# A change to a kernel

A Trainium2 kernel in raw Bass. Each change is traced through the code before it is run; then its result is given, and at the end why.

## The kernel

This version passes the check below. Parts that the changes do not touch are left out, as marked.

~~~python
import math
from contextlib import ExitStack
import concourse.bass as bass
from concourse import mybir
F32 = mybir.dt.float32
F32R = mybir.dt.float32r
U32 = mybir.dt.uint32
I32 = mybir.dt.int32
ACT = mybir.ActivationFunctionType
ALU = mybir.AluOpType
X = mybir.AxisListType.X
P = 128
NQ = 512
E = 512
NK = 8192
H = 16
D = E // H
ET = E // P
QT = NQ // P
HG = P // D
NG = H // HG
# ... lines 22 to 24 left out
CH = 512
# ... lines 26 to 38 left out
ROWS = NX * CAP
ROW = E + 1 + NX
SPILL = ROWS + 2 * NQ
# ... lines 42 to 83 left out
def stream_idle(nc, pe, idle, bank, count):
    pe.wait_ge(idle.made, 1)
    for _ in range(count):
        nc.tensor.matmul(bank, idle.tile[:, 0:P], idle.tile[:, :], start=True, stop=True)
def norm_transpose(nc, pe, xn, ident, banks, ready, turned):
    for t in range(QT):
        pe.wait_ge(ready, t + 1)
        for d in range(ET):
            last = nc.tensor.transpose(banks[t][:, d * P:(d + 1) * P], xn[:, t, d * P:(d + 1) * P],
                                       ident[:, :])
# ... lines 94 to 98 left out
def make_identity(nc, pool, ident, zeroed, made):
    nc.gpsimd.memset(ident[:, :], 0.0).then_inc(zeroed, 1)
    pool.wait_ge(zeroed, 1)
    nc.gpsimd.affine_select(out=ident[:, :], in_=ident[:, :], compare_op=ALU.not_equal, fill=1.0,
                            base=0, pattern=[[-1, P]], channel_multiplier=1).then_inc(made, 1)
def split_chunk_high(nc, act, a, n, i, b, parts=1):
    act.wait_ge(a.c_loaded[b], 16 * (i + 1))
    nc.scalar.activation(a.c_hi[b][:, :, :], a.c[b][:, :, :], ACT.Copy).then_inc(a.c_hi_ready, parts)
def split_chunk_low(nc, dve, a, n, b, parts=1):
# ... lines 108 to 116 stand in the diff
    wq_hi, wq_lo = (sb(f"pq_wq_{n}", [P, ET, E], F32R) for n in ("hi", "lo"))
    xt_hi, xt_lo = (sb(f"pq_xt_{n}", [P, ET, NQ], F32R) for n in ("hi", "lo"))
    w = sb("pq_w", [P, ET, 2 * E])
    q_hi, q_lo = a.q_hi, a.q_lo
    stats = sb("pq_stats", [P, QT, 6])
# ... lines 122 to 125 left out
    var_ready, root_ready = map(sem, ("pq_var_ready", "pq_root_ready"))
    turn = [ctx.enter_context(nc.psum_tensor(f"{u}pq_turn{d}", [P, NQ], F32)) for d in range(ET)]
    proj = [ctx.enter_context(nc.psum_tensor(f"{u}pq_proj{g}", [P, NQ], F32)) for g in range(NG)]
    w_loaded, chain, normed, turned, xt_ready = map(sem, (
        "pq_w_loaded", "pq_chain", "pq_normed", "pq_turned", "pq_xt_ready"))
    projected, hi_ready, lo_ready, zeroed, ident_made, kv_loaded, w_hi_ready, w_lo_ready = map(sem, (
        "pq_projected", "pq_hi_ready", "pq_lo_ready", "pq_zeroed", "pq_ident_made", "pq_kv_loaded",
        "pq_w_hi_ready", "pq_w_lo_ready"))
    x_loaded = [sem(f"pq_x_loaded{t}") for t in range(QT)]
    wq_hi_ready, wq_lo_ready, xt_lo_ready = map(sem, ("pq_wq_hi_ready", "pq_wq_lo_ready", "pq_xt_lo_ready"))
    with opened() as block:
        @block.sync
        def _(sp):
            for t in range(QT):
                sp.dma_start(x_sb[:, t, :], x_dram.rearrange("a (t p) e -> p (a t) e", p=P)[:, t, :]).then_inc(x_loaded[t], 16)
            sp.dma_start(wq[:, :, :], w_in[:, 0:E].rearrange("(t p) f -> p t f", p=P)).then_inc(w_loaded, 16)
            sp.dma_start(bq[:, :], b_cols[:, 0:NG]).then_inc(w_loaded, 16)
            sp.dma_start(w[:, :, :], w_in[:, E:3 * E].rearrange("(t p) f -> p t f", p=P)).then_inc(kv_loaded, 16)
            sp.dma_start(a.bk[:, :], b_cols[:, NG:2 * NG]).then_inc(a.biases, 16)
            for g in range(NG):
                sp.dma_start(a.bv[:, g:g + 1], b_in[2 * E + g * P:2 * E + (g + 1) * P].rearrange("(p a) -> p a", a=1)).then_inc(a.biases, 16)
            for b in range(len(a.c)):
                sp.dma_start(a.c[b][:, :, :], c_dram.rearrange("(t p) n -> p t n", p=P)[:, :, b * CH:(b + 1) * CH]
                             ).then_inc(a.c_loaded[b], 16)
        @block.gpsimd
        def _(pool):
            if idle is not None:
                nc.gpsimd.memset(idle.tile[:, :], 1.0).then_inc(idle.made, 1)
            make_identity(nc, pool, ident, zeroed, ident_made)
        @block.vector
        def _(dve):
            norm_vector(nc, dve, x_sb, xn, stats, mv, var, root, rstd, chain, var_ready, root_ready, normed, x_loaded)
# ... lines 158 to 168 left out
            for g in range(NG):
                if g == 1:
                    split_chunk_low(nc, dve, a, 0, 0, parts)
                dve.wait_ge(hi_ready, g + 1)
                nc.vector.scalar_tensor_tensor(q_lo[:, g, :], proj[g][:, :], bq[:, g:g + 1], q_hi[:, g, :].bitcast(F32),
                                               ALU.add, ALU.subtract).then_inc(lo_ready, 1)
        @block.tensor
        def _(pe):
            if idle is not None:
                stream_idle(nc, pe, idle, proj[NG - 1][:, :], 24)
            pe.wait_ge(ident_made, 1)
            norm_transpose(nc, pe, xn, ident, turn, normed, turned)
            pe.wait_ge(xt_ready, QT)
            for g in range(NG):
                for a, (lhs, rhs) in enumerate(((wq_hi, xt_hi), (wq_lo, xt_hi), (wq_hi, xt_lo))):
                    if g == 0 and a == 1:
                        pe.wait_ge(wq_lo_ready, 1)
                    if g == 0 and a == 2:
                        pe.wait_ge(xt_lo_ready, QT)
                    for d in range(ET):
                        last = nc.tensor.matmul(proj[g][:, :], lhs[:, d, g * P:(g + 1) * P], rhs[:, d, :],
                                                start=(a == 0 and d == 0), stop=(a == 2 and d == ET - 1))
                last.then_inc(projected, 1)
        @block.scalar
        def _(act):
            norm_scalar(nc, act, var, root, var_ready, root_ready)
            act.wait_ge(w_loaded, 32)
            nc.scalar.activation(wq_hi[:, :, :], wq[:, :, :], ACT.Copy).then_inc(wq_hi_ready, 1)
            for t in range(QT):
                act.wait_ge(turned, t + 1)
                nc.scalar.activation(of_tile(xt_hi, t), turned_tile(turn, t), ACT.Copy).then_inc(xt_ready, 1)
            act.wait_ge(kv_loaded, 16)
            for d in range(ET):
                nc.scalar.activation(a.w_hi[:, d, :], w[:, d, :], ACT.Copy).then_inc(w_hi_ready, 1)
            for g in range(NG):
                if g == 1:
                    split_chunk_high(nc, act, a, 0, 0, 0, parts)
# ... lines 206 to 212 stand in the diff
    STEPS = NG * KT
    DOUBLES = STEPS // 2
    w_hi, w_lo, bk, c, c_loaded = a.w_hi, a.w_lo, a.bk, a.c[0], a.c_loaded[0]
    a.c_hi.append(sb("c_hi1", [P, ET, CH], F32R))
    a.c_lo.append(sb("c_lo1", [P, ET, CH], F32R))
# ... lines 218 to 222 left out
    o = ctx.enter_context(nc.psum_tensor("as_o", [P, NQ], F32))
    proj = ctx.enter_context(nc.psum_tensor("as_proj", [P, CH], F32))
    s_ready = [sem(f"s_ready{r}") for r in range(SR)]
    p_ready, p_used, p_summed = ([sem(f"p_{n}{r}") for r in range(PR)] for n in ("ready", "used", "summed"))
    v_done, v_ready, k_done, k_hi_ready, k_lo_ready, o_added = map(sem, (
        "v_done", "v_ready", "k_done", "k_hi_ready", "k_lo_ready", "o_added"))
    zeros, blank_meta = sb("zeros", [P, E]), sb("blank_meta", [P, ROWS // P, 1 + NX])
    blank_set, blank_numbered = map(sem, ("blank_set", "blank_numbered"))
# ... lines 231 to 237 stand in the diff
    def splits_of(n, j):
        if n == 0 and j < ET - 1:
            return [(1, d) for d in ((0, 1), (2,), (3,))[j]]
        if j == 0:
            return [(n + 1, ET - 1)] if n + 1 < NCH else []
        first = DOUBLES - ET + 1
        return [(n + 2, j - first)] if j >= first and n + 2 < NCH else []
    def slot(n, step, pair):
        use = 2 * (STEPS * n + step) + pair
        return use % SR, use // SR
    def exped(n, step, pair):
# ... lines 249 to 255 stand in the diff
                sp.wait_ge(c_lo_ready, ET * m)
                sp.dma_start(c[:, :, :], c_dram.rearrange("(t p) n -> p t n", p=P)[:, :, bass.ds(m * CH, CH)]).then_inc(c_loaded, 16)
            load_chunk(1)
            sp.wait_ge(blank_set, 2)
            sp.wait_ge(blank_numbered, 1)
            for t in range(ROWS // P):
                sp.dma_start(slots_dram[t * P:(t + 1) * P, 0:E], zeros[:, :]).then_inc(blanked, 16)
                sp.dma_start(acc_dram[NQ + t * P:NQ + (t + 1) * P, :], zeros[:, :]).then_inc(blanked, 16)
            sp.dma_start(slots_dram[0:ROWS, E:ROW].rearrange("(t p) f -> p t f", p=P), blank_meta[:, :, :]).then_inc(blanked, 16)
# ... lines 265 to 267 left out
            for to, src in zip(late, late_dram):
                sp.dma_start(to, src).then_inc(a.late_loaded, 16)
            sp.wait_ge(a.late_loaded, 16 * len(late))
            sp.wait_ge(blanked, 16 * (2 * ROWS // P + 1))
        @block.gpsimd
        def _(pool):
            nc.gpsimd.memset(zeros[:, :], 0.0).then_inc(blank_set, 1)
            nc.gpsimd.memset(blank_meta[:, :, :], 0.0).then_inc(blank_set, 1)
            pool.wait_ge(blank_set, 2)
            nc.gpsimd.iota(blank_meta[:, :, 0:1].bitcast(I32), pattern=[[P, ROWS // P], [0, 1]], base=NQ,
                           channel_multiplier=1).then_inc(blank_numbered, 1)
            for m in range(1, NCH):
                b = m % 2
                for d in range(ET):
                    pool.wait_ge(c_hi_ready, ET * m + d + 1)
                    nc.gpsimd.tensor_tensor(c_lo[b][:, d, :], c[:, d, :], c_hi[b][:, d, :].bitcast(F32),
                                            ALU.subtract).then_inc(c_lo_ready, 1)
        @block.tensor
        def _(pe):
            def bank_kept(n, j):
                earlier = [(n, k) for k in range(j)] + [(n - 1, k) for k in range(DOUBLES)]
                m, kind, i = output_of(*max(at for at in earlier if at[0] >= 0 and output_of(*at))) if n + j else FIRST[-1]
                if kind == "v":
                    pe.wait_ge(v_ready, KT * m + i + 1)
                else:
                    pe.wait_ge(k_lo_ready, NG * m + i + 1)
            def project(m, kind, i, bank):
# ... lines 295 to 301 left out
                for part, (lhs, rhs) in enumerate(products):
                    for d in range(ET):
# ... lines 304 to 307 left out
                        last = nc.tensor.matmul(bank, left, right, start=(part == 0 and d == 0),
                                                stop=(part == 2 and d == ET - 1))
                last.then_inc(v_done if kind == "v" else k_done, 1)
            def scores(n, step):
                g, t = step // KT, step % KT
# ... lines 313 to 319 stand in the diff
                        m, rest = before // (2 * STEPS), before % (2 * STEPS)
                        pe.wait_ge(p_ready[rest // 2 % PR], exped(m, rest // 2, rest % 2))
                for part, (keys, queries) in enumerate(((k_hi, q_hi), (k_lo, q_hi), (k_hi, q_lo))):
                    for j in range(HG):
                        rows, r = slice(j * D, (j + 1) * D), slot(n, step, j // 2)[0]
                        last = nc.tensor.matmul(s[r][:, j % 2 * NQ:(j % 2 + 1) * NQ], keys[rows, g, t * P:(t + 1) * P],
                                                queries[rows, g, :], start=(part == 0), stop=(part == 2))
                        if part == 2 and j % 2 == 1:
                            last.then_inc(s_ready[r], 1)
            def outputs(n, step):
# ... lines 330 to 336 stand in the diff
                    feats = slice(g * P + j * D, g * P + (j + 1) * D)
                    last = nc.tensor.matmul(o[j * D:(j + 1) * D, :], v[b][:, t, feats], p[step % PR][:, j * NQ:(j + 1) * NQ],
                                            start=(t == 0), stop=(t == KT - 1))
                last.then_inc(p_used[step % PR], 1)
            def outputs_behind(n, step):
                if step >= 0:
                    outputs(n, step)
                elif n > 0:
                    outputs(n - 1, step + STEPS)
            for output, bank in zip(FIRST, first_banks):
                project(*output, bank)
            for n in range(NCH):
                for j in range(DOUBLES):
                    scores(n, 2 * j)
                    if output_of(n, j):
                        bank_kept(n, j)
                        project(*output_of(n, j), proj[:, :])
                    else:
# ... lines 355 to 359 left out
            for step in (STEPS - 2, STEPS - 1):
                outputs(NCH - 1, step)
        @block.scalar
        def _(act):
            def keep(m, kind, i, bank):
                b = m % 2
                if kind == "v":
# ... lines 367 to 369 left out
                    nc.scalar.activation(v[b][:, i, :], bank, ACT.Copy).then_inc(v_ready, 1)
                else:
                    act.wait_ge(k_done, NG * m + i + 1)
                    nc.scalar.activation(k_hi[:, i, :], bank, ACT.Identity, bias=bk[:, i:i + 1]).then_inc(k_hi_ready, 1)
# ... lines 374 to 379 left out
            def exps(n, step):
                wait_reuse(act, p_used[step % PR], turn(n, step) - 1)
                wait_reuse(act, p_summed[step % PR], turn(n, step) - 1)
                for pair in range(2):
                    r, before = slot(n, step, pair)
                    act.wait_ge(s_ready[r], before + 1)
                    nc.scalar.activation(p[step % PR][:, pair * 2 * NQ:(pair + 1) * 2 * NQ], s[r][:, :], ACT.Exp,
                                         scale=SCALE).then_inc(p_ready[step % PR], 1)
# ... lines 388 to 399 left out
        def _(dve):
# ... lines 401 to 404 left out
            def add_probabilities(n, step):
                g, t = step // KT, step % KT
                sums = p_sum[:, g * (HG * NQ):(g + 1) * (HG * NQ)]
                dve.wait_ge(p_ready[step % PR], exped(n, step, 1))
                if n == 0 and t == 0:
                    nc.vector.tensor_copy(sums, p[step % PR][:, :]).then_inc(p_summed[step % PR], 1)
                else:
                    if t > 0:
                        dve.wait_ge(p_summed[(step - 1) % PR], turn(n, step - 1))
                    nc.vector.tensor_tensor(sums, sums, p[step % PR][:, :], ALU.add).then_inc(p_summed[step % PR], 1)
            def add_outputs(n, g):
                dve.wait_ge(o_done, NG * n + g + 1)
                if n == 0:
                    nc.vector.tensor_copy(o_acc[:, g, :], o[:, :]).then_inc(o_added, 1)
                else:
                    nc.vector.tensor_tensor(o_acc[:, g, :], o_acc[:, g, :], o[:, :], ALU.add).then_inc(o_added, 1)
# ... lines 421 to 439 left out
def cross_output(nc, ctx, opened, u, wo, bo, bv, o_acc, p_sum, x_sb, good):
    sb = lambda n, s, d=F32: ctx.enter_context(nc.sbuf_tensor(u + n, s, d))
    sem = lambda n: ctx.enter_context(nc.semaphore(u + n))
# ... lines 443 to 459 left out
    with opened() as block:
        @block.gpsimd
        def _(pool):
            nc.gpsimd.memset(ones[:, :], 1.0).then_inc(ones_set, 1)
# ... lines 464 to 485 left out
        def _(act):
            act.wait_ge(ones_set, 1)
            nc.scalar.activation(table_loader[:, :], ones[:, 0:1], ACT.Ln).then_inc(loaded_table, 1)
            for g in range(NG):
                act.wait_ge(totalled, g + 1)
                nc.scalar.activation(log[:, g, :], total[g][:, :], ACT.Ln).then_inc(logged, 1)
            for g in range(NG):
                act.wait_ge(logged, g + 1)
                nc.scalar.activation(guess[:, g, :], log[:, g, :], ACT.Exp, scale=-1.0).then_inc(guessed, 1)
        @block.vector
        def _(dve):
# ... lines 497 to 511 left out
            for t in range(QT):
                dve.wait_ge(bias_added, 1)
                nc.vector.tensor_tensor(x_sb[:, t, :], x_sb[:, t, :], bo_all[:, :], ALU.add).then_inc(biased, 1)
# ... lines 515 to 519 left out
            for t in range(QT):
                dve.wait_ge(projected, t + 1)
                dve.wait_ge(biased, t + 1)
                nc.vector.tensor_tensor(x_sb[:, t, :], x_sb[:, t, :], out[t][:, :], ALU.add).then_inc(added, 1)
def self_attention(nc, ctx, opened, u, wv, bv, wo, bo, ident, x_sb, prefetch, idle):
    sb = lambda n, s, d=F32: ctx.enter_context(nc.sbuf_tensor(u + n, s, d))
    sem = lambda n: ctx.enter_context(nc.semaphore(u + n))
# ... lines 527 to 536 left out
    proj = [ctx.enter_context(nc.psum_tensor(f"{u}sa_proj{d}", [P, NQ], F32)) for d in range(ET)]
    chain, normed, turned, xt_ready, v_done, v_ready, biased, projected, added = map(sem, (
# ... lines 539 to 542 left out
    with opened() as block:
        if prefetch:
            @block.sync
            def _(sp):
                prefetch(sp)
        @block.tensor
        def _(pe):
# ... lines 550 to 564 left out
            for f in range(ET):
                pe.wait_ge(v_ready, f + 1)
# ... lines 567 to 573 left out
        def _(act):
            nc.scalar.activation(wv_hi[:, :, :], wv[:, :, :], ACT.Copy).then_inc(w_hi_ready, 1)
            norm_scalar(nc, act, var, root, var_ready, root_ready)
            nc.scalar.activation(wo_hi[:, :, :], wo[:, :, :], ACT.Copy).then_inc(w_hi_ready, 1)
            for t in range(QT):
                act.wait_ge(turned, t + 1)
                nc.scalar.activation(of_tile(xt_hi, t), turned_tile(turn, t), ACT.Copy).then_inc(xt_ready, 1)
            for f in range(ET):
                act.wait_ge(v_done, f + 1)
                nc.scalar.activation(vt_hi[:, f, :], proj[f][:, :], ACT.Identity, bias=bv[:, f:f + 1]).then_inc(vt_hi_ready, 1)
        @block.vector
        def _(dve):
# ... lines 586 to 596 left out
            for f in range(ET):
                dve.wait_ge(vt_hi_ready, f + 1)
                nc.vector.scalar_tensor_tensor(vt_lo[:, f, :], proj[f][:, :], bv[:, f:f + 1], vt_hi[:, f, :].bitcast(F32),
                                               ALU.add, ALU.subtract).then_inc(v_ready, 1)
            for t in range(QT):
                dve.wait_ge(normed, t + 1)
                nc.vector.tensor_tensor(x_sb[:, t, :], x_sb[:, t, :], bo[:, :], ALU.add).then_inc(biased, 1)
            for t in range(QT):
                dve.wait_ge(projected, t + 1)
                dve.wait_ge(biased, t + 1)
                nc.vector.tensor_tensor(x_sb[:, t, :], x_sb[:, t, :], turn[t][:, :], ALU.add).then_inc(added, 1)
def route(nc, ctx, opened, u, w_gate, b_out, ident, x_sb, r, good, idle):
    retired = list(nc.released_uncleared_semaphores) if good is not None else []
    sb = lambda n, s, d=F32: ctx.enter_context(nc.sbuf_tensor(u + n, s, d))
    sem = lambda n: ctx.enter_context(nc.semaphore(u + n))
# ... lines 612 to 619 left out
    before = sb("ro_before", [P, P])
# ... lines 621 to 628 left out
    first, second = r.chosen[:, 0, :, :], r.chosen[:, 1, :, :]
# ... lines 630 to 642 left out
    weights_turned, combine_t_ready, ranked, hi_ready, lo_ready, done = map(sem, (
        "ro_weights_turned", "ro_combine_t_ready", "ro_ranked", "ro_hi_ready", "ro_lo_ready", "ro_done"))
    with opened() as block:
        @block.sync
        def _(sp):
            sp.dma_start(wg[:, :, :], w_gate.rearrange("(t p) e -> p t e", p=P)).then_inc(small, 16)
            sp.dma_start(r.bo[:, :], b_out).then_inc(small, 16)
        @block.gpsimd
        def _(pool):
            for first in (n for n in retired if n - 1 not in retired):
                end = next(n for n in range(first, first + len(retired) + 1) if n not in retired)
                nc.gpsimd.sem_clear(range(first, end))
# ... lines 655 to 671 left out
            for t in range(QT):
                pool.wait_ge(hi_ready, 1)
                nc.gpsimd.tensor_tensor(r.x_lo[:, t, :], xn[:, t, :], r.x_hi[:, t, :].bitcast(F32), ALU.subtract).then_inc(lo_ready, 1)
# ... lines 675 to 707 left out
        def _(act):
            norm_scalar(nc, act, var, root, var_ready, root_ready)
            for t in range(QT):
                act.wait_ge(turned, t + 1)
                nc.scalar.activation(of_tile(xt, t), turned_tile(turn, t), ACT.Copy).then_inc(xt_ready, 1)
            act.wait_ge(gated, 1)
            nc.scalar.activation(gate_t[:, :], gate_rows[0:NX, :], ACT.Copy).then_inc(gate_kept, 1)
            nc.scalar.activation(r.x_hi[:, :, :], xn[:, :, :], ACT.Copy).then_inc(hi_ready, 1)
            act.wait_ge(gap_ready, 1)
            nc.scalar.activation(ratio[:, :], gap[:, :], ACT.Exp).then_inc(ratio_ready, 1)
            act.wait_ge(weights_turned, 1)
            nc.scalar.activation(r.combine_t[:, :], turned_weights[:, :], ACT.Copy).then_inc(combine_t_ready, 1)
        @block.vector
        def _(dve):
# ... lines 722 to 740 left out
            nc.vector.tensor_tensor(r.mask[:, 0:QT, :], first[:, :, :], second[:, :, :], ALU.add).then_inc(masked, 1)
# ... lines 742 to 764 left out
class ExpertInputs:
# ... lines 766 to 771 left out
    def name_semaphores(self, nc, ctx):
        sem = lambda n: ctx.enter_context(nc.semaphore(f"{self.u}ei_{n}"))
# ... lines 774 to 784 left out
    def load_first(self, sp, w_in, b_in, w_out):
        sp.dma_start(self.b_hidden[:, :, :], b_in).then_inc(self.biases, 16)
# ... lines 787 to 789 left out
def send_to_experts(nc, ctx, opened, w_in, b_in, w_out, ident, x_sb, out_dram, r, inputs, slots_dram, acc_dram, sent, meta_loaded, landed,
                    last_loaded, idle):
    sb = lambda n, s, d=F32: ctx.enter_context(nc.sbuf_tensor(f"se_{n}", s, d))
    sem = lambda n: ctx.enter_context(nc.semaphore(f"se_{n}"))
# ... lines 794 to 814 left out
    parts = sb("parts", [P, E])
# ... lines 816 to 833 left out
    with opened() as block:
        @block.sync
        def _(sp):
            def load_tokens(e):
                sp.dma_start(tokens[:, :], slots_dram[bass.ds(e * CAP, P), 0:E]).then_inc(tokens_loaded, 16)
                sp.dma_start(tail_tokens[:, :], slots_dram[bass.ds(e * CAP + P, D), 0:E]).then_inc(tokens_loaded, 16)
            def expert(e, last):
                first = isinstance(e, int) and e == 0
                for mc in range(NMC):
                    n = NMC * e + mc
                    if mc == 1 and first:
                        for t in range(QT):
                            sp.wait_ge(x_stands, t + 1)
                            sp.dma_start(acc_dram[t * P:(t + 1) * P, :], x_sb[:, t, :]).then_inc(x_stored, 16)
# ... lines 848 to 860 left out
            sp.dma_start(out_rows, acc_dram[0:NQ, :]).then_inc(r.stored, 16)
        @block.gpsimd
        def _(pool):
# ... lines 864 to 871 left out
            for e in range(NX):
                nc.gpsimd.dma_start(meta[:, :], slots_dram[e * CAP:e * CAP + P, E:ROW]).then_inc(meta_loaded, 16)
                nc.gpsimd.dma_start(tail_meta[:, :], slots_dram[e * CAP + P:(e + 1) * CAP, E:ROW]).then_inc(meta_loaded, 16)
# ... lines 875 to 896 left out
        def _(pe):
# ... lines 898 to 940 left out
            def turn_hidden(e, mc):
# ... lines 942 to 948 left out
                nc.tensor.transpose(ht[:, 1, 0:P], tail_pre[:, :], ident[:, :]).then_inc(h_turned, 1)
# ... lines 950 to 980 left out
            def join_parts(e):
                pe.wait_ge(parts_ready, e + 1)
                nc.tensor.matmul(tp[0:D, :], joins[:, :], parts[:, :], start=True, stop=True).then_inc(joined, 1)
            def expert(e, last):
                first = isinstance(e, int) and e == 0
# ... lines 986 to 1049 left out
        def _(dve):
# ... lines 1051 to 1074 left out
            def keep_rows(e, index):
                dve.wait_ge(y_done, NMC * index)
                wait_reuse(dve, joined, e)
                nc.vector.tensor_copy(parts[:, :], tp[:, :]).then_inc(parts_ready, 1)
# ... lines 1079 to 1093 left out
            def expert(e, last):
                first = isinstance(e, int) and e == 0
# ... lines 1096 to 1098 left out
                for mc in range(NMC):
# ... lines 1100 to 1110 left out
                    if mc == 0 and first:
                        dve.wait_ge(biased, 1)
                        for t in range(QT):
                            nc.vector.tensor_tensor(x_sb[:, t, :], x_sb[:, t, :], bias_banks[t], ALU.add).then_inc(x_stands, 1)
# ... lines 1115 to 1125 left out
            def keep_last():
                dve.wait_ge(tail_done, 1)
                wait_reuse(dve, joined, NX - 1)
                nc.vector.tensor_copy(parts[:, :], tp[:, :]).then_inc(parts_ready, 1)
# ... lines 1130 to 1148 left out
            nc.vector.tensor_reduce(joins[:, :], ident[:, :].rearrange("p (i j) -> p j i", j=D), X, ALU.add).then_inc(joins_made, 1)
# ... lines 1150 to 1152 left out
class Stage:
    def __init__(self, nc):
        self.retired = list(nc.released_uncleared_semaphores)
        self.programs = {}
# ... lines 1157 to 1162 left out
    def sync(self, program):
        self.programs["sync"] = program
    def gpsimd(self, program):
        self.programs["gpsimd"] = program
    def vector(self, program):
        self.programs["vector"] = program
    def tensor(self, program):
# ... lines 1170 to 1175 stand in the diff
        eng.sem_inc(met, 1)
        eng.wait_ge(met, 5 * times)
    def run(eng, name):
        experts.programs[name](eng)
        flag = eng.value_load(again[:, :], min_val=0, max_val=1)
        with eng.If(flag > 0):
# ... lines 1182 to 1184 left out
            for k, stage in enumerate(stages):
                if name == "gpsimd":
                    for first in (n for n in stage.retired if n - 1 not in stage.retired):
                        end = next(n for n in range(first, first + len(stage.retired) + 1) if n not in stage.retired)
                        nc.gpsimd.sem_clear(range(first, end))
                meet(eng, 2 * k + 1)
                if name in stage.programs:
                    stage.programs[name](eng)
                meet(eng, 2 * k + 2)
    with nc.Block() as block:
        @block.sync
        def _(sp):
            run(sp, "sync")
            sp.wait_ge(stored, 16)
            sp.wait_ge(landed, 2 * 16 * NX)
        @block.gpsimd
        def _(pool):
            run(pool, "gpsimd")
        @block.vector
        def _(dve):
            run(dve, "vector")
        @block.tensor
        def _(pe):
            run(pe, "tensor")
        @block.scalar
        def _(act):
            run(act, "scalar")
def any_stream(nc, ctx, opened, c_dram, k_hi_dram, k_lo_dram, v_dram, q_stack, a):
    sb = lambda n, s, d=F32: ctx.enter_context(nc.sbuf_tensor("any_" + n, s, d))
    sem = lambda n: ctx.enter_context(nc.semaphore("any_" + n))
# ... lines 1215 to 1224 left out
    k_hi_ready, k_lo_ready, v_ready = map(sem, ("sc_k_hi_ready", "sc_k_lo_ready", "sc_v_ready"))
# ... lines 1226 to 1230 left out
    with opened() as block:
        @block.sync
        def _(sp):
            def pair(i, last):
                for b in range(2):
# ... lines 1236 to 1243 left out
                    sp.wait_ge(v_ready, KT * (n + 1))
# ... lines 1245 to 1255 left out
        def _(dve):
            dve.wait_ge(a.biases, 16 * (1 + NG))
            def pair(i, last):
                for b in range(2):
# ... lines 1260 to 1268 left out
                    for t in range(KT):
                        dve.wait_ge(v_done, KT * n + t + 1)
                        nc.vector.tensor_copy(v[b][:, t, :], vp[t][:, :]).then_inc(v_ready, 1)
            rolled(dve, PAIRS, pair)
        @block.tensor
        def _(pe):
            def pair(i, last):
                for b in range(2):
# ... lines 1277 to 1285 left out
                    wait_reuse(pe, v_ready, KT * n)
# ... lines 1287 to 1294 left out
        def _(act):
            act.wait_ge(a.biases, 16 * (1 + NG))
            def pair(i, last):
                for b in range(2):
                    n = 2 * i + b
                    if not (last and b == 1):
                        wait_reuse(act, v_done, KT * n)
                        split_chunk_high(nc, act, a, n + 1, i + b, 1 - b)
                    wait_reuse(act, stored[b], STORES * i)
                    for g in range(NG):
                        act.wait_ge(k_done, NG * n + g + 1)
                        nc.scalar.activation(k_hi[b][:, g, :], kp[g][:, :], ACT.Identity,
                                             bias=bk[:, g:g + 1]).then_inc(k_hi_ready, 1)
            rolled(act, PAIRS, pair)
def any_maxima(nc, ctx, opened, k_hi_dram, k_lo_dram, ident, q_stack):
    sb = lambda n, s, d=F32: ctx.enter_context(nc.sbuf_tensor(n, s, d))
    sem = lambda n: ctx.enter_context(nc.semaphore(n))
# ... lines 1312 to 1329 left out
    with opened() as block:
        @block.sync
        def _(sp):
            def pair(i, last):
                for b in range(2):
                    h = 2 * i + b
                    rows = bass.ds(h * D, D)
                    wait_reuse(sp, head_reduced[b], i)
                    sp.dma_start(q[b][:, :].bitcast(F32),
                                 q_stack[0:3 * D, bass.ds(h * NQ, NQ)].bitcast(F32)).then_inc(loaded[b], 16)
                    sp.dma_start(k[b][0:D, :].bitcast(F32), k_hi_dram[rows, :]).then_inc(loaded[b], 16)
                    sp.dma_start(k[b][D:2 * D, :].bitcast(F32), k_lo_dram[rows, :]).then_inc(loaded[b], 16)
                    sp.dma_start(k[b][2 * D:3 * D, :].bitcast(F32), k_hi_dram[rows, :]).then_inc(loaded[b], 16)
            rolled(sp, H // 2, pair)
            sp.wait_ge(row_ready, 1)
            sp.dma_start(q_stack[3 * D:QROWS, :].bitcast(F32), minus_row[:, :].bitcast(F32)).then_inc(placed, 16)
            sp.wait_ge(placed, 16)
        @block.tensor
        def _(pe):
            def pair(i, last):
                for b in range(2):
                    h = 2 * i + b
                    pe.wait_ge(loaded[b], LOADS * (i + 1))
                    for u in range(UNITS):
                        kb, qt, r = u // QT, u % QT, u % 2
                        wait_reuse(pe, reduced[r], PER * h + u // 2)
                        for n in range(KB // 512):
                            cols = slice(kb * KB + n * 512, kb * KB + (n + 1) * 512)
                            last = nc.tensor.matmul(s[r][:, n * 512:(n + 1) * 512], q[b][:, qt * P:(qt + 1) * P],
                                                    k[b][:, cols], start=True, stop=True)
                        last.then_inc(scored[r], 1)
            rolled(pe, H // 2, pair)
            pe.wait_ge(negated, H)
            nc.tensor.transpose(s[0][0:H * QT, 0:P], minus_max[:, :], ident[:, :]).then_inc(turned, 1)
        @block.vector
        def _(dve):
            with dve.Fori(0, H // 2) as i:
                for b in range(2):
                    h = 2 * i + b
                    for u in range(UNITS):
                        kb, qt, r = u // QT, u % QT, u % 2
                        dve.wait_ge(scored[r], PER * h + u // 2 + 1)
                        nc.vector.reduce_max(block_max[b][:, qt, kb:kb + 1], s[r][:, :], X).then_inc(reduced[r], 1)
                    for r in range(2):
                        dve.wait_ge(reduced[r], PER * (h + 1))
                    nc.vector.reduce_max(head_max[b][:, :], block_max[b][:, :, :], X).then_inc(head_reduced[b], 1)
                    dve.wait_ge(head_reduced[b], i + 1)
                    nc.vector.tensor_scalar(minus_max[:, bass.ds(h * QT, QT)], head_max[b][:, :], -1.0, None,
                                            ALU.mult).then_inc(negated, 1)
        @block.scalar
        def _(act):
            act.wait_ge(turned, 1)
            nc.scalar.activation(minus_row[:, :], s[0][0:H * QT, 0:P], ACT.Copy).then_inc(row_ready, 1)
# ... lines 1383 to 1389 left out
def any_attend(nc, ctx, opened, k_hi_dram, k_lo_dram, v_dram, q_stack, o_acc, p_sum, late, late_dram):
    sb = lambda n, s, d=F32: ctx.enter_context(nc.sbuf_tensor(n, s, d))
    sem = lambda n: ctx.enter_context(nc.semaphore(n))
# ... lines 1393 to 1422 left out
    with opened() as block:
        @block.gpsimd
        def _(pool):
            for c in range(CB):
                wait_reuse(pool, ones_set, c)
                nc.gpsimd.memset(k[c][3 * D:QROWS, :, :].bitcast(F32), 1.0).then_inc(ones_set, 1)
            pool.wait_ge(ones_set, CB)
            nc.gpsimd.memset(p_sum[:, :], 0.0).then_inc(zeroed, 1)
            pool.wait_ge(zeroed, 1)
            nc.gpsimd.memset(o_acc[:, :, :], 0.0).then_inc(zeroed, 1)
        @block.sync
        def _(sp):
            def iteration(it, last):
                for c in range(CB):
                    end = (c + 1) * KT - 1
                    wait_reuse(sp, p_used[end % PR], used(it, end) - TPR)
                    any_keys(sp, k, v, loaded, c, it // PER_GROUP, it % PER_GROUP * CB + c, k_hi_dram, k_lo_dram, v_dram)
            for to, src in zip(late, late_dram):
                sp.dma_start(to, src).then_inc(late_loaded, 16)
            rolled(sp, ITERS, iteration)
            sp.wait_ge(late_loaded, 16 * len(late))
# ... lines 1444 to 1482 left out
        def _(act):
            def iteration(it, last):
                for u in range(2 * TILES):
                    t, pair = u // 2, u % 2
                    if pair == 0:
                        wait_reuse(act, p_used[t % PR], used(it, t) - 1)
                        wait_reuse(act, p_summed[t % PR], summed(it, t) - 1)
                    act.wait_ge(s_ready[u % SR], s_uses[u % SR] * it + u // SR + 1)
                    nc.scalar.activation(p[t % PR][:, pair * 2 * NQ:(pair + 1) * 2 * NQ], s[u % SR][:, :], ACT.Exp,
                                         scale=SCALE).then_inc(p_ready[t % PR], 1)
            rolled(act, ITERS, iteration)
        @block.vector
        def _(dve):
            dve.wait_ge(zeroed, 2)
            def iteration(it, last):
                g = it // PER_GROUP
                sums = p_sum[:, bass.ds(g * (HG * NQ), HG * NQ)]
                for t in range(TILES):
                    wait_reuse(dve, p_summed[(t - 1) % PR], summed(it, t - 1))
                    dve.wait_ge(p_ready[t % PR], exped(it, 2 * t + 1))
                    nc.vector.tensor_tensor(sums, sums, p[t % PR][:, :], ALU.add).then_inc(p_summed[t % PR], 1)
                dve.wait_ge(o_done, used(it, TILES - 1))
                wait_reuse(dve, o_added, it)
                nc.vector.tensor_tensor(o_acc[:, bass.ds(g, 1), :], o_acc[:, bass.ds(g, 1), :],
                                        o[:, :].rearrange("p (a q) -> p a q", a=1), ALU.add).then_inc(o_added, 1)
            rolled(dve, ITERS, iteration)
def any_experts(nc, ctx, opened, w_in, b_in, w_out, ident, x_sb, out_dram, r, inputs):
    u = "any_ex_"
    sb = lambda n, s, d=F32: ctx.enter_context(nc.sbuf_tensor(u + n, s, d))
    sem = lambda n: ctx.enter_context(nc.semaphore(u + n))
# ... lines 1513 to 1543 left out
    with opened() as block:
        @block.sync
        def _(sp):
# ... lines 1547 to 1558 left out
            for t in range(QT):
                sp.wait_ge(x_stands, QT * STEPS + t + 1)
                sp.dma_start(out_view[:, t, :], x_sb[:, t, :]).then_inc(r.stored, 16)
            sp.wait_ge(r.stored, 16 * QT)
        @block.gpsimd
        def _(pool):
            rounds = r.numbers[:, :].rearrange("p (r n) -> p r n", n=COLS)
            nc.gpsimd.iota(rounds[:, :, 0:P], pattern=[[SLOTS, ROUNDS], [1, P]], base=0, channel_multiplier=0,
                           allow_small_or_imprecise_dtypes=True).then_inc(numbered, 1)
            for copy in range(2):
                pool.wait_ge(numbered, copy + 1)
                nc.gpsimd.iota(rounds[:, :, P + copy * PAIRED:P + (copy + 1) * PAIRED], pattern=[[SLOTS, ROUNDS], [1, PAIRED]],
                               base=P, channel_multiplier=0, allow_small_or_imprecise_dtypes=True).then_inc(numbered, 1)
        @block.tensor
        def _(pe):
# ... lines 1574 to 1588 left out
            def output(e, mc):
# ... lines 1590 to 1641 left out
            def expert(e, last):
                first = isinstance(e, int) and e == 0
# ... lines 1644 to 1701 left out
        def _(dve):
# ... lines 1703 to 1712 left out
            def add(e, tiles):
                dve.wait_ge(x_stands, QT * (e + 1))
                dve.wait_ge(scattered, 2 * e + tiles[0] // 2 + 1)
                for t in tiles:
                    nc.vector.scalar_tensor_tensor(x_sb[:, t, :], move[:, t % 2, :], r.combine[:, t, bass.ds(expert_of(e), 1)],
                                                   x_sb[:, t, :], ALU.mult, ALU.add).then_inc(x_stands, 1)
            def expert(e, last):
                first = isinstance(e, int) and e == 0
# ... lines 1721 to 1751 left out
            for t in range(QT):
                nc.vector.tensor_tensor(x_sb[:, t, :], x_sb[:, t, :], bias_banks[t], ALU.add).then_inc(x_stands, 1)
# ... lines 1754 to 1756 left out
def routing(nc, ctx, u, numbers):
# ... lines 1758 to 1770 left out
    r.numbered, r.stored = (ctx.enter_context(nc.semaphore(f"{u}ff_{n}")) for n in ("numbered", "stored"))
    return r
def any_path(nc, whole, experts, stored, landed, again, dram, ident, x_sb):
    x, ctx_t, xw_in, xb_in, xb_cols, xw_out, xb_out, sw_in, sb_cols, sw_out, sb_out, w_gate, w_in, b_in, w_out, b_out, out = dram
# ... lines 1775 to 1777 left out
    met = whole.enter_context(nc.semaphore("any_met"))
    stages = []
    def stage():
        stages.append(Stage(nc))
        return stages[-1]
    with ExitStack() as cross:
        keep = lambda n, s, d=F32, ctx=cross: ctx.enter_context(nc.sbuf_tensor("any_" + n, s, d))
        with ExitStack() as inner:
            a = Ahead()
            sem = lambda n: inner.enter_context(nc.semaphore("any_" + n))
# ... lines 1788 to 1790 left out
            q_stack = keep("q_stack", [QROWS, H * NQ], F32R, inner)
            with ExitStack() as stream:
                a.q_hi, a.q_lo = (keep(f"q_{n}", [P, NG, NQ], F32R, stream) for n in ("hi", "lo"))
                a.w_hi, a.w_lo = (keep(f"w_{n}", [P, ET, 2 * E], F32R, stream) for n in ("hi", "lo"))
                a.bk = keep("bk", [P, NG], F32, stream)
# ... lines 1796 to 1802 stand in the diff
                any_maxima(nc, s, stage(), k_hi_dram, k_lo_dram, ident, q_stack)
            right = lambda n, s: cross.enter_context(nc.sbuf_tensor("any_" + n, s, F32, side="right"))
            late = [right(n, s) for n, s in (("xwo", [P, ET, E]), ("xbo", [P, E]), ("swv", [P, ET, E]), ("sbv", [P, ET]),
                                            ("swo", [P, ET, E]), ("sbo", [P, E]))]
            late_dram = [width_first(xw_out), xb_out.partition_broadcast(P), width_first(sw_in[:, 2, :]),
                         sb_cols[:, 2 * ET:3 * ET], width_first(sw_out), sb_out.partition_broadcast(P)]
            xwo, xbo, swv, sbv, swo, sbo = late
            o_acc = keep("o_acc", [P, NG, NQ], F32, inner)
            p_sum = keep("p_sum", [P, H * NQ], F32, inner)
            with ExitStack() as s:
                any_attend(nc, s, stage(), k_hi_dram, k_lo_dram, v_dram, q_stack, o_acc, p_sum, [t[:] for t in late], late_dram)
            with ExitStack() as s:
                cross_output(nc, s, stage(), "any_", xwo, xbo, a.bv, o_acc, p_sum, x_sb, None)
        with ExitStack() as s:
            self_attention(nc, s, stage(), "any_", swv, sbv, swo, sbo, ident, x_sb, None, None)
    with ExitStack() as last:
        r = routing(nc, last, "any_", ROUNDS * COLS)
        with ExitStack() as s:
            route(nc, s, stage(), "any_", w_gate, b_out, ident, x_sb, r, None, None)
        inputs = ExpertInputs(nc, last, "any_", 2)
        inputs.name_semaphores(nc, last)
        with ExitStack() as s:
            any_experts(nc, s, stage(), w_in, b_in, w_out, ident, x_sb, out, r, inputs)
    run_stages(nc, experts, stored, landed, stages, again, met)
def perceiver_layer(nc, x, ctx_t, xw_in, xb_in, xb_cols, xw_out, xb_out, sw_in, sb_cols, sw_out, sb_out, w_gate,
                    w_in, b_in, w_out, b_out, out):
    dram = (x, ctx_t, xw_in, xb_in, xb_cols, xw_out, xb_out, sw_in, sb_cols, sw_out, sb_out, w_gate, w_in, b_in, w_out, b_out, out)
    slots_dram = nc.dram_tensor("slots_scratch", [SPILL, ROW], F32, kind="Internal").ap()
    acc_dram = nc.dram_tensor("acc_scratch", [NQ + ROWS, E], F32, kind="Internal").ap()
    width_first = lambda w: w.rearrange("(t p) f -> p t f", p=P)
    with ExitStack() as whole:
        keep = lambda n, s, d=F32, ctx=whole: ctx.enter_context(nc.sbuf_tensor(n, s, d))
        sem = lambda n: whole.enter_context(nc.semaphore(n))
        x_sb = keep("x_sb", [P, QT, E])
        ident = keep("ident", [P, P])
        good = keep("good", [P, 1])
        again = keep("again", [1, 1], I32)
        idle = Idle()
        idle.tile, idle.made = keep("idle_tile", [P, NQ], mybir.dt.bfloat16), sem("idle_made")
# ... lines 1842 to 1844 left out
        blanked, sent, meta_loaded, landed, last_loaded, stored = map(sem, (
# ... lines 1846 to 1848 left out
        late, at = [], nc.sbuf_top
        for n, shape in (("xwo", [P, ET, E]), ("xbo", [P, E]), ("swv", [P, ET, E]), ("sbv", [P, ET]), ("swo", [P, ET, E]), ("sbo", [P, E])):
            late.append(nc.alloc_sbuf_tensor_at(n, shape, F32, offset=at))
            at += max(4 * math.prod(shape[1:]), 32)
        xwo, xbo, swv, sbv, swo, sbo = late
        late_dram = [width_first(xw_out), xb_out.partition_broadcast(P), width_first(sw_in[:, 2, :]),
                     sb_cols[:, 2 * ET:3 * ET], width_first(sw_out), sb_out.partition_broadcast(P)]
        with ExitStack() as cross:
            o_acc = keep("o_acc", [P, NG, NQ], F32, cross)
            p_sum = keep("p_sum", [P, H * NQ], F32, cross)
            a.bv = keep("as_bv", [P, NG], F32, cross)
            with ExitStack() as near:
                a.bk = keep("as_bk", [P, NG], F32, near)
# ... lines 1862 to 1871 stand in the diff
            inputs = ExpertInputs(nc, ffn, "", NMC)
            inputs.name_semaphores(nc, ffn)
            with ExitStack() as s:
                self_attention(nc, s, nc.Block, "", swv, sbv, swo, sbo, ident, x_sb,
                               lambda sp: inputs.load_first(sp, w_in, b_in, w_out), idle)
# ... lines 1877 to 1879 left out
            with ExitStack() as s:
                route(nc, s, nc.Block, "", w_gate, b_out, ident, x_sb, r, good, idle)
            with ExitStack() as s:
                experts = Stage(nc)
                send_to_experts(nc, s, experts, w_in, b_in, w_out, ident, x_sb, out, r, inputs, slots_dram, acc_dram, sent, meta_loaded,
                                landed, last_loaded, idle)
        any_path(nc, whole, experts, stored, landed, again, dram, ident, x_sb)
def kernel(**inputs):
# ... lines 1888 to 1891 left out
    arrays = {
        "x": a["x"],
        "ctx_t": a["ctx_1024"][0].T,
        "xw_in": a["L0_xattn_in_proj_weight"].T,
        "xb_in": a["L0_xattn_in_proj_bias"],
        "xb_cols": a["L0_xattn_in_proj_bias"].reshape(3 * ET, P).T,
# ... lines 1898 to 1904 left out
        "w_in": a["L0_ffn_W_in"].reshape(NX * E, M),
# ... lines 1906 to 1916 left out
~~~

## The check

Each version is built for the chip and then run in the instruction-level simulator with its race detector on. The run must end, and the outputs must be finite and agree with the reference within bounds. A version can fail by a data race, a semaphore race, a deadlock, NaN or inf, wrong values, a read of memory that it has not written, or a refusal by the build. The simulator fills memory that was never written with NaN and refuses most reads of bytes that still belong to an earlier tile.

## Change 1, to the kernel above

~~~diff
--- before.py
+++ after.py
@@ -108,9 +108,9 @@
     dve.wait_ge(a.c_hi_ready, parts * (n + 1))
     nc.vector.tensor_tensor(a.c_lo[b][:, :, :], a.c[b][:, :, :], a.c_hi[b][:, :, :].bitcast(F32),
                             ALU.subtract).then_inc(a.c_lo_ready, parts)
-def project_queries(nc, ctx, opened, u, parts, x_dram, c_dram, w_in, b_in, b_cols, x_sb, ident, a, idle):
+def project_queries(nc, ctx, held, opened, u, parts, x_dram, c_dram, w_in, b_in, b_cols, x_sb, ident, a, idle):
     sb = lambda n, s, d=F32: ctx.enter_context(nc.sbuf_tensor(u + n, s, d))
-    sem = lambda n: ctx.enter_context(nc.semaphore(u + n))
+    sem = lambda n: held.enter_context(nc.semaphore(u + n))
     wq = sb("pq_wq", [P, ET, E])
     bq = sb("pq_bq", [P, NG])
     xn = sb("pq_xn", [P, QT, E])
@@ -206,7 +206,7 @@
                 act.wait_ge(projected, g + 1)
                 nc.scalar.activation(q_hi[:, g, :], proj[g][:, :], ACT.Identity,
                                      bias=bq[:, g:g + 1]).then_inc(hi_ready, 1)
-def attend_stream(nc, ctx, c_dram, o_acc, p_sum, a, late, late_dram, slots_dram, acc_dram, blanked):
+def attend_stream(nc, ctx, opened, c_dram, o_acc, p_sum, a, late, late_dram, slots_dram, acc_dram, blanked):
     sb = lambda n, s, d=F32: ctx.enter_context(nc.sbuf_tensor(f"as_{n}", s, d))
     sem = lambda n: ctx.enter_context(nc.semaphore(f"as_{n}"))
     SR, PR = 3, 4
@@ -231,7 +231,7 @@
     o_done = p_used[PR - 1]
     FIRST = [(0, "v", 0), (0, "k", 0), (0, "v", 1), (0, "v", 2)]
     TURNS = [(0, "k", 1), (0, "v", 3), (0, "k", 2), (1, "v", 0), (0, "k", 3), (1, "k", 0), (1, "v", 1), (1, "v", 2)]
-    first_banks = [proj[:, :], o[:, :], s[0][:, 0:NQ], s[0][:, NQ:2 * NQ]]
+    first_banks = [s[0][:, 0:NQ], s[0][:, NQ:2 * NQ], s[1][:, 0:NQ], o[:, :]]
     def output_of(n, j):
         ahead, kind, i = TURNS[j]
         return (n + ahead, kind, i) if n + ahead < NCH else None
@@ -249,7 +249,7 @@
         return 2 * (STEPS // PR) * n + 2 * (step // PR) + pair + 1
     def turn(n, step):
         return STEPS // PR * n + step // PR + 1
-    with nc.Block() as block:
+    with opened() as block:
         @block.sync
         def _(sp):
             def load_chunk(m):
@@ -313,7 +313,7 @@
                 if t == 0:
                     pe.wait_ge(k_lo_ready, NG * n + g + 1)
                 if n == 0 and step == 0:
-                    pe.wait_ge(v_ready, len(FIRST) - 1)
+                    pe.wait_ge(v_ready, len(FIRST) - 2)
                 for pair in range(2):
                     before = 2 * (STEPS * n + step) + pair - SR
                     if before >= 0:
@@ -330,7 +330,9 @@
                 b, g, t = n % 2, step // KT, step % KT
                 if t == 0:
                     wait_reuse(pe, o_added, NG * n + g)
-                if g == 0:
+                if n == 0 and step == 0:
+                    pe.wait_ge(v_ready, len(FIRST) - 1)
+                elif g == 0:
                     pe.wait_ge(v_ready, KT * n + t + 1)
                 pe.wait_ge(p_ready[step % PR], exped(n, step, 1))
                 for j in range(HG):
@@ -1170,6 +1172,28 @@
         self.programs["tensor"] = program
     def scalar(self, program):
         self.programs["scalar"] = program
+def run_on(nc, first, then):
+    with nc.Block() as block:
+        @block.sync
+        def _(sp):
+            first.programs["sync"](sp)
+            then.programs["sync"](sp)
+        @block.gpsimd
+        def _(pool):
+            first.programs["gpsimd"](pool)
+            then.programs["gpsimd"](pool)
+        @block.vector
+        def _(dve):
+            first.programs["vector"](dve)
+            then.programs["vector"](dve)
+        @block.tensor
+        def _(pe):
+            first.programs["tensor"](pe)
+            then.programs["tensor"](pe)
+        @block.scalar
+        def _(act):
+            first.programs["scalar"](act)
+            then.programs["scalar"](act)
 def run_stages(nc, experts, stored, landed, stages, again, met):
     def meet(eng, times):
         eng.drain()
@@ -1796,7 +1820,7 @@
                 a.c_hi, a.c_lo = ([keep(f"c_{n}0", [P, ET, CH], F32R, stream)] for n in ("hi", "lo"))
                 with ExitStack() as s:
                     a.c = [keep(f"c{b}", [P, ET, CH], F32, stream) for b in range(2)]
-                    project_queries(nc, s, stage(), "any_", 1, x, ctx_t, xw_in, xb_in, xb_cols, x_sb, ident, a, None)
+                    project_queries(nc, s, s, stage(), "any_", 1, x, ctx_t, xw_in, xb_in, xb_cols, x_sb, ident, a, None)
                 with ExitStack() as s:
                     any_stream(nc, s, stage(), ctx_t, k_hi_dram, k_lo_dram, v_dram, q_stack, a)
             with ExitStack() as s:
@@ -1862,10 +1886,12 @@
                 a.q_hi, a.q_lo = (keep(f"as_q_{n}", [P, NG, NQ], F32R, near) for n in ("hi", "lo"))
                 a.c = [keep("as_c", [P, ET, CH], F32, near)]
                 a.c_hi, a.c_lo = ([keep(f"as_c_{n}0", [P, ET, CH], F32R, near)] for n in ("hi", "lo"))
+                first, stream = Stage(nc), Stage(nc)
                 with ExitStack() as s:
-                    project_queries(nc, s, nc.Block, "", ET, x, ctx_t, xw_in, xb_in, xb_cols, x_sb, ident, a, idle)
+                    project_queries(nc, s, near, first, "", ET, x, ctx_t, xw_in, xb_in, xb_cols, x_sb, ident, a, idle)
                 with ExitStack() as s:
-                    attend_stream(nc, s, ctx_t, o_acc, p_sum, a, [t[:] for t in late], late_dram, slots_dram, acc_dram, blanked)
+                    attend_stream(nc, s, stream, ctx_t, o_acc, p_sum, a, [t[:] for t in late], late_dram, slots_dram, acc_dram, blanked)
+                    run_on(nc, first, stream)
             with ExitStack() as s:
                 cross_output(nc, s, nc.Block, "", xwo, xbo, a.bv, o_acc, p_sum, x_sb, good)
         with ExitStack() as ffn:
~~~

### Trace

1. The hunks in order.
   - `project_queries` gains `held`; its semaphores come from `held`, its SBUF and PSUM still from `ctx`.
   - `attend_stream` gains `opened`.
   - `first_banks` goes from `proj, o, s[0], s[0]` to `s[0]` low, `s[0]` high, `s[1]` low, `o`.
   - `with nc.Block()` becomes `with opened()`.
   - The wait in `scores(0, 0)` drops from `v_ready` 3 to 2.
   - `outputs(0, 0)` waits for `v_ready` 3 in place of 1.
   - `run_on` is new: per engine, the first program, then the second, in one block.
   - The any-path call passes `s, s`.
   - The main path builds two Stages, leaves the first `ExitStack` before the second allocates, and emits both with `run_on`.

2. Names and deferred emission. `Stage` stores the programs and `run_on` calls them later. Both functions define sync, gpsimd, vector, tensor and scalar programs, so each key exists. `len(a.c)` is 1 on the main path, so the late call of the sync closure still loads only chunk 0. Appending to `a.c_hi` gives index 1, while the first program uses `b = 0`. The semaphores live in `near`, which closes after `run_on`, so no number is reused between the two halves. Nothing fails here.

3. The lowered `v_ready` count. `FIRST` holds v0, k0, v1, v2. `scores(0, 0)` writes `s[0]` (v0 and k0) and `s[1]` (v1 in its low half). `v_ready` 2 means v0 and v1 were kept, and `k_lo_ready` 1 means k0 was read by its last reader. v2 lies in `o`, first overwritten by `outputs(0, 0)`, which now waits for 3. `bank_kept(0, 0)` takes `FIRST[-1]`, also `v_ready` 3. For `g == 0` with t = 1 and up, the `elif` keeps `KT * n + t + 1`. These counts close.

4. What the removed block end carried. Formerly every engine finished `project_queries` before any engine began `attend_stream`. Now each engine runs on alone. The buffers of the first half come from `s`, which closes before the second half allocates, so the same SBUF bytes and PSUM banks are handed out again. Every first write of the second half to bytes, or to a PSUM bank and quadrant, that the first half used therefore needs an order against the last access there of the first half on other engines. The diff adds no wait in the sync, gpsimd, vector or scalar programs of `attend_stream`.

5. Q operands. Is `q_lo` complete before `scores(0, 0)`? That waits for `k_lo_ready` 1. The second vector program comes after the first in program order, and the Trainium skill says of the PSUM page's queues that VectorE and ScalarE are strict FIFO. `k_hi` likewise follows `q_hi` on ScalarE. This is ordered in substance.

6. PSUM layout of the first half: four `turn` tensors, then four `proj` tensors, each [128, 512] fp32, which is 2048 bytes or one bank: `turn` 0 to 3, `proj` 4 to 7. In the second half `s` has SR = 3 tensors indexed to 2 * NQ columns, two banks each; its allocation is in left-out lines. With `o` and `proj` after it, `s` is banks 0 to 5, `o` is 6, `proj` is 7.

7. The first three of `first_banks` are then banks 0, 1, 2, formerly `turn[0..2]`. TensorE waited for `xt_ready` and `xt_lo_ready` to reach QT inside the first half, so the readers of `turn` are done. These three close, given that layout.

8. The fourth is `o`, bank 6, formerly `proj[2]`. Its readers are ScalarE's `q_hi[:, 2, :]` activation and VectorE's `scalar_tensor_tensor` for g = 2, which signals `lo_ready` 3. Does TensorE wait for either? After its g = 3 matmuls the printed code goes to `project(*output, bank)`. The waits inside `project` are left out, but that function is unchanged, and no printed line makes TensorE wait for `hi_ready` or `lo_ready`. A wait on `c_lo_ready` would be met by `split_chunk_low`, which VectorE issues at `g == 1`, ahead of the g = 1 and g = 2 reads. So no printed line orders the write of v2 into bank 6 after VectorE's read of `proj[2]`. The PSUM page states that TensorE writing a bank and quadrant while VectorE reads it is a collision. This is likely a race, subject to the left-out waits.

9. `proj` of the second half, bank 7, formerly `proj[3]`. It is first written at `project(*output_of(0, 0), proj)`, after `scores(0, 0)` waited for `k_lo_ready` 1, which lies behind VectorE's g = 3. `s[2]`, banks 4 and 5, is first used by scores for step 1, later still. Both close.

10. SBUF layout of the first half, per partition from the common base: `pq_wq` 0 to 8192, `pq_bq` about 32 bytes, `pq_xn` to about 16416, `wq_hi` to 24608, `wq_lo` to 32800, `xt_hi` to 40992, `xt_lo` to 49184, `pq_w` (4 * 1024 * 4 = 16384) to 65568, then small statistics.

11. SBUF of the second half: `c_hi1` 0 to 8192 and `c_lo1` to 16384. Then come left-out lines that must hold `k_hi`, `k_lo`, two `v` and four `p`. `k_hi` and `k_lo` as [128, 4, 512] at 4 bytes reach 32768. `p` is read by VectorE without the `bitcast(F32)` used on F32R tensors, which suggests 2-byte elements: `v` 2 * 4096 and `p` 4 * 4096 reach 57344. `zeros`, 2048 bytes, would then be 57344 to 59392, inside `pq_w`, with `blank_meta` after it. The dtypes are not printed; 4-byte `p` and `v` would move `zeros` to 81920, above the first half.

12. Who orders the write of `zeros`? On GpSimd the printed order is the idle memset, `make_identity`, then `nc.gpsimd.memset(zeros[:, :], 0.0)` with no wait between. `pq_w` is written by the SP load that signals `kv_loaded`, then read by ScalarE (`a.w_hi`) after `kv_loaded` 16. GpSimd waits for neither. The load is issued behind the four x loads, `wq` and `bq`, while the memset comes a few short instructions into GpSimd's queue. With that layout the memset and the load write the same bytes unordered, and the later one destroys the other's data: either `w` is zeroed or the blank rows take weights. Even a moderate shift of `zeros` leaves it over `xt_lo` or `pq_w`.

13. `c_hi1` over `pq_wq`: it needs `c_loaded` 32, whose load waits for `c_lo_ready` ET, issued by VectorE at `g == 1`, after `wq_lo`. Closed. `c_lo1` covers `pq_bq`, which VectorE reads up to g = 3; GpSimd writes it after `c_hi_ready` 5, and where ScalarE issues that split is left out. This stays undecided.

14. `load_chunk(1)` overwrites `as_c` after `c_lo_ready` reaches 4, and the low split is the last reader of chunk 0 unless left-out lines read it. Closed for the printed lines.

15. Weighing. The GpSimd memsets of `zeros` and `blank_meta` follow `make_identity` with no wait and very probably land in `pq_w` while SP is loading it; this would be met earliest and on every schedule. The write of `o` against the read of `proj[2]` is a second unordered pair. Both are accesses to one memory that nothing printed orders, so a data race is the forecast. Doubt remains because the layout and the waits in `project` are partly left out.

Verdict before the run: it fails with a data race (chance of passing: 17 in 100).

### Result

The version failed with a data race.

~~~text
PsumBankConflict: PSUM bank conflict (core 0): PE WRITE(as_o) and the earlier Activation READ(pq_proj2) both use PSUM bank 6, partitions 0-31, and nothing orders them: the earlier instruction is Activation instruction #14 and engine PE is only synchronized with Activation instructions through #12.
Prior Instruction I-8128 : ACT Activation wait:S[pq_projected]>=3 out=[dt.float32r@as_q_hi_set+1024:[[2048, 128], [1, 512]]] in=[dt.float32@pq_proj2_set:[[512, 128], [1, 512]], dt.float32@pq_bq_set+2:[[4, 128], [1, 1]], 1, 0] func=ActivationFunctionType.Identity  update:S[pq_hi_ready]++1
Current Instruction I-1410 :  PE Matmult out=[dt.float32@as_o_set:[[512, 128], [1, 512]]] in=[dt.float32r@as_w_hi_set+512:[[4096, 128], [1, 512]], dt.float32r@as_c_hi0_set+256:[[2048, 128], [1, 128]]] start_tensor_calc=True stop_tensor_calc=False tile_size=(128, 128) tile_position=(0, 0) 
~~~

## Trying a fix

Step 8 found this: TensorE's v2 write into `as_o`, bank 6, follows ScalarE's read of `pq_proj2`, Activation #14, while TensorE is synchronized through #12. The moved `first_banks` exposes it. Waiting for all NG `lo_ready` counts before v2 covers both readers and step 13's bias.

~~~diff
--- before.py
+++ after.py
@@ -134,4 +134,5 @@
     x_loaded = [sem(f"pq_x_loaded{t}") for t in range(QT)]
     wq_hi_ready, wq_lo_ready, xt_lo_ready = map(sem, ("pq_wq_hi_ready", "pq_wq_lo_ready", "pq_xt_lo_ready"))
+    a.q_lo_ready = lo_ready
     with opened() as block:
         @block.sync
@@ -214,4 +215,5 @@
     DOUBLES = STEPS // 2
     w_hi, w_lo, bk, c, c_loaded = a.w_hi, a.w_lo, a.bk, a.c[0], a.c_loaded[0]
+    q_lo_ready = a.q_lo_ready
     a.c_hi.append(sb("c_hi1", [P, ET, CH], F32R))
     a.c_lo.append(sb("c_lo1", [P, ET, CH], F32R))
@@ -347,4 +349,6 @@
                     outputs(n - 1, step + STEPS)
             for output, bank in zip(FIRST, first_banks):
+                if output == FIRST[-1]:
+                    pe.wait_ge(q_lo_ready, NG)
                 project(*output, bank)
             for n in range(NCH):
~~~

VectorE raises `lo_ready` after `hi_ready`, so count NG = 4 places both readers of every projection bank before v2. Neither reader needs a later TensorE instruction, so no cycle appears, and v0, k0 and v1 may still start earlier. The remaining risk is a hidden SBUF reuse, chiefly `zeros` or `c_lo1`, whose layout or issue point is left out. The run did reach v2 without reporting one, which favours a pass. Chance of passing: 72 in 100.

The patched version passed the check.

The run confirms that the `lo_ready` wait orders `as_o` behind `pq_proj2`; the patched version was not run on a chip. It cures the fault but adds more order than bank 6 needs: count 3 covers both readers, and step 9 already closes bank 7 by the printed lines. It gives up the overlap of v2 with VectorE's g = 3 read. "covers both readers and step 13's bias" guesses at ScalarE's left-out split; no run tested that. "The moved `first_banks` exposes it" is wrong: the removed block end exposes it. The old list put k0 in `o` and v0 in `proj`, banks 6 and 7, so in the joined block it would have needed the same kind of wait, and sooner.

## Why change 1 failed

Two engines on one PSUM bank and quadrant need an order between them; the rule is in the Trainium skill's PSUM page and in the message. Before the change, each half had its own `nc.Block()`, whose end kept TensorE out of the second half until the reads of the first had ended. `run_on` puts both halves in one block, and nothing in its place holds the v2 matmuls behind ScalarE's read of `proj[2]`. The page says that the chip does not arbitrate. On a chip such an overlap could give wrong results; this version was not run on one.

The trace in hindsight. The headline cause was wrong: step 15 put the GpSimd memsets first, while step 8, ranked second, held the real fault.

Step 8 decided it, although it singled out VectorE's read; the message names ScalarE's, which the same step lists as a reader.

Step 12, "the memset and the load write the same bytes unordered", is not borne out: the patched version leaves those memsets and adds only a TensorE wait, so the check finds no such race. Step 15's "on every schedule" falls with it. Both rested on step 11's guessed 2-byte `v` and `p`; with 4 bytes its own sum puts `zeros` at 81920, above 65568.

The message confirms step 6's bank 6 for `o`. The pass shows no race on step 13's `c_lo1` in the patched version, but does not tell whether the fourth `lo_ready` count had a part in that.

To carry over. When two blocks that reuse the same PSUM are joined into one, list for each bank and quadrant the last access of each engine in the first half, and find what holds every other engine's first access there in the second half behind it.
